# A change to a kernel

A Trainium2 kernel in raw Bass. Each change is traced through the code before it is run; then its result is given, and at the end why.

## The inputs

From the reference program:

~~~python
kernel_name = 'mk_adaln_attn_ffn_d1_seqx_r4_f3e687'
~~~

The reference program's inputs, by name, type and shape:

~~~text
x: float32 [4, 512, 512]
fside_BxSxS_0: float32 [4, 512, 512]
cond_512: float32 [4, 128]
L0_cond_w: float32 [512]
L0_cond_u: float32 [512]
L0_attn_Wq: float32 [512, 2048]
L0_attn_Wk: float32 [512, 2048]
L0_attn_Wv: float32 [512, 2048]
L0_attn_Wo: float32 [2048, 512]
L0_attn_betas: float32 [1, 16, 1, 128]
L0_cond2_w: float32 [512]
L0_cond2_u: float32 [512]
L0_ffn_W1: float32 [2048, 512]
L0_ffn_W2: float32 [512, 2048]
L0_ffn_W3: float32 [2048, 512]
~~~

## The kernel

This version passes the check below. Parts that the changes do not touch are left out, as marked.

~~~python
from contextlib import ExitStack
import concourse.bass as bass
from concourse import mybir
F32 = mybir.dt.float32
F32R = mybir.dt.float32r
ALU = mybir.AluOpType
ACT = mybir.ActivationFunctionType
AX_X = mybir.AxisListType.X
P = 128
NB = 4
T = 512
C = 512
NC = C // P
H = 16
SEG = 128
NSEG = T // SEG
NG = 8
NN = NB * NG
HID = 2048
SCALE = float(P) ** -0.5
RSQ = float(HID) ** -0.5
NEG = -3.0e38
NEAR_ONE = 1.0 - 2.0 ** -24
NRING = 6
VW = 144
NSTAGE = 4
class Passed:
    def __init__(self, e):
        self.e = e
        self.past = {}
    def wait_ge(self, sem, value):
        if value > self.past.get(sem.name, 0):
            self.past[sem.name] = value
            self.e.wait_ge(sem, value)
def seg(s):
    return slice(SEG * s, SEG * s + SEG)
TILES = [(i, b, c) for i, b, cs in ((0, 0, (0, 1, 2, 3)), (0, 1, (0, 1, 2, 3)), (1, 0, (0, 1, 2, 3)),
                                    (0, 2, (0, 1, 2, 3)), (1, 1, (0, 1)), (0, 3, (0, 1, 2, 3)), (1, 1, (2, 3)),
                                    (1, 2, (0, 1, 2, 3)), (1, 3, (0, 1, 2, 3))) for c in cs]
NT = len(TILES)
NA = 24
FIRSTS = [t for t, x in enumerate(TILES) if x[0] == 0]
SCAN = (("df", 1200), ("nf", 1200), ("er", 0), ("di", 80), ("ni", 80), ("db", 1200), ("mn", 420), ("nb", 1200),
        ("ek", 0), ("d2", 740), ("n2", 740), ("mu", 490), ("ekv", 0), ("d3", 690), ("eu", 0), ("rc0", 900),
        ("rc1", 900), ("euv", 0), ("rc2", 900), ("rc3", 900), ("oy", 740), ("yh", 0))
HADAMARD = (("load", 0), ("lv0", 1380), ("lv1", 1380), ("lv2", 1380), ("lv3", 1380), ("mult", 300), ("hi", 300),
            ("lo", 1250))
MODULATE = (("zload", 600), ("zsig", 600), ("t0", 690), ("t1", 690), ("t2", 690), ("t3", 690),
            ("z0", 0), ("z1", 0), ("z2", 0), ("z3", 0))
STEPS = [(name, t, cost) for t in range(4, NA) for name, cost in SCAN]
STEPS += [("hstart", 0, 3000)] + [(name, i - 1 if name == "mult" else i, cost) for i in range(8)
                                  for name, cost in HADAMARD if (name, i) != ("mult", 0)] + [("mult", 7, 300)]
STEPS += [(name, b, cost) for b in range(2) for name, cost in MODULATE]
NSLOT = 8
ROOM = (700, 1000, 1000, 1400, 900, 700, 900, 1000)
BURST_ROOM = (700, 900, 2200, 4500, 3600, 4800, 2900, 4400)
def is_burst(n):
    return n % 4 == 0 and n > 0
def shared_out():
    upto, at, left = {}, 0, 0
    for n in range(NN):
        for k in range(NSLOT):
            left = min(left, 0) + (BURST_ROOM if is_burst(n) else ROOM)[k]
            gate = k in (1, 2, 3)
            while at < len(STEPS) and left > 0:
                name, i, cost = STEPS[at]
                if name == "mult" and not gate:
                    break
                if name == "z0" and i == 1 and n < NN - 1:
                    break
                if name == "df" and TILES[i][:2] == (0, 2) and n < 7:
                    break
                if name == "df" and TILES[i][:2] == (0, 3) and n < 15:
                    break
                at += 1
                left -= cost
                if name == "mult":
                    break
            upto[n, k] = at
    return upto, at
UPTO, DONE = shared_out()
LATE = (("zload", 0), ("zsig", 0), ("zt", 690), ("zh", 0), ("zl", 690))
FSTEPS = [(name, t, cost) for t in range(NA, NT) for name, cost in SCAN + LATE]
FROOM = (1400, 1400, 1900, 1900)
LAST_ROOM = (3500, 3500, 3500, 3500)
def shared_out_ffn():
    upto, at, left = {}, 0, 0
    for u in range(17):
        for k in range(4):
            left = min(left, 0) + (FROOM if u else LAST_ROOM)[k]
            while at < len(FSTEPS) and left > 0:
                left -= FSTEPS[at][2]
                at += 1
            upto[u, k] = at
    assert at == len(FSTEPS)
    return upto
FUPTO = shared_out_ffn()
def weight_stream():
    stream = [("v", 0), ("k", 0), ("q", 0)]
    for n in range(NN):
        if n + 1 < NN:
            stream.append(("v", n + 1))
        if is_burst(n):
            stream += [("o", 8 * (n // 4 - 1) + i) for i in range(8)]
        if n + 1 < NN:
            stream += [("k", n + 1), ("q", n + 1)]
    stream += [("1", 0), ("3", 0)] + [("o", 8 * 7 + i) for i in range(8)] + [("2", 0)]
    for g in range(1, 2 * NG):
        stream += [("1", g), ("3", g), ("2", g)]
    return stream
STREAM = weight_stream()
PLACE = {x: i for i, x in enumerate(STREAM)}
NW = len(STREAM)
def places():
    slot, before, at = [], [], 0
    last = {}
    for i in range(NW):
        while STREAM[i][0] in "o2" and last.get(at % NRING) in (PLACE["1", 0], PLACE["3", 0]):
            at += 1
        slot.append(at % NRING)
        before.append(last.get(at % NRING, -1))
        last[at % NRING] = i
        at += 1
    return slot, before
SLOT, BEFORE = places()
def kept(i):
    kind, m = STREAM[i]
    return kind in "vkqo" and m < 8
def again(i):
    kind, m = STREAM[i]
    return kind in "vkqo" and m >= 8
def by_scalar(i):
    return STREAM[i][0] in "ovk132" or i < 3
SPLIT = [i for i in range(NW) if not again(i)]
NS = len(SPLIT)
SPLIT_NO = {i: k for k, i in enumerate(SPLIT)}
HI_A = [sum(2 for j in SPLIT if j < i and by_scalar(j)) for i in range(NW + 1)]
HI_P = [sum(2 for j in SPLIT if j < i and not by_scalar(j)) for i in range(NW + 1)]
def saves(slot, i):
    return sum(1 for j in range(i) if SLOT[j] == slot and kept(j))
def fetches(slot, i):
    return sum(1 for j in range(i) if SLOT[j] == slot and again(j))
def adaln_attn_ffn(nc, xT_d, fT_d, cond_d, wu_d, wq_d, wk_d, wv_d, wo_d, betas_d,
                   w1_d, w3_d, w2_d, ident_d, mask_d, had_d, out_d):
    beta_s = nc.dram_tensor("beta_s", [2, H, P], F32).ap()
    ratio_s = nc.dram_tensor("ratio_s", [NB, NC, P, T], F32).ap()
    x1_s = nc.dram_tensor("x1_s", [NB, P, NC, T], F32).ap()
    w2_s = nc.dram_tensor("w2_s", [8, P, 16, 64], F32).ap()
    high_s = {k: nc.dram_tensor(f"high_{k}", [8, P, 1024], F32).ap() for k in "vkqo"}
    low_s = {k: nc.dram_tensor(f"low_{k}", [8, P, 1024], F32).ap() for k in "vkqo"}
    weights_d = {"q": wq_d, "k": wk_d, "v": wv_d, "o": wo_d, "1": w1_d, "3": w3_d}
    with ExitStack() as ctx:
        def sb(stack, name, shape, dt=F32):
            return stack.enter_context(nc.sbuf_tensor(name, shape, dt))
        def sems(names):
            return [ctx.enter_context(nc.semaphore(n)) for n in names.split()]
        G = [ctx.enter_context(nc.psum_tensor(f"psG{i}", [P, 512], F32)) for i in range(2)]
        X = [ctx.enter_context(nc.psum_tensor(f"psX{i}", [P, 512], F32)) for i in range(2)]
        Y = [ctx.enter_context(nc.psum_tensor(f"psY{i}", [P, 512], F32)) for i in range(2)]
        Z = [ctx.enter_context(nc.psum_tensor(f"psZ{i}", [P, 512], F32)) for i in range(2)]
        yh = [sb(ctx, f"yh{i}", [P, NC, T], F32R) for i in range(2)]
        yl = [sb(ctx, f"yl{i}", [P, NC, T], F32R) for i in range(2)]
        wh = [sb(ctx, f"wh{i}", [P, 1024], F32R) for i in range(NRING)]
        wl = [sb(ctx, f"wl{i}", [P, 1024], F32R) for i in range(NRING)]
        stage = [sb(ctx, f"stage{i}", [P, 512]) for i in range(NSTAGE)]
        wu = sb(ctx, "wu", [P, 4, NC])
        ucut = sb(ctx, "ucut", [P, 2, NC])
        dec0 = sb(ctx, "dec0", [P, 2, NC])
        dec = sb(ctx, "dec", [P, NB, 2, NC])
        gain = sb(ctx, "gain", [P, NB, 2, NC])
        ends = sb(ctx, "ends", [P, 2, NB, 2, NC])
        last = sb(ctx, "last", [P, 2])
        tf = sb(ctx, "tf", [P, 4, NB])
        sb(ctx, "pad0", [P, 8])
        two = ExitStack()
        kx = [sb(two, f"kx{i}", [P, T]) for i in range(2)]
        EK, EKV, EU, EUV, NF, DF, ER, OY = (
            sb(two, n, [P, T]) for n in ("EK", "EKV", "EU", "EUV", "NF", "DF", "ER", "OY"))
        NBK = sb(two, "NBK", [P, T])
        DBK = sb(two, "DBK", [P, T])
        two.close()
        three = ExitStack()
        HA = [sb(three, f"HA{i}", [P, 1024]) for i in range(2)]
        HB, HO = (sb(three, n, [P, 1024]) for n in ("HB", "HO"))
        HH = sb(three, "HH", [P, 1024], F32R)
        HL = sb(three, "HL", [P, 1024], F32R)
        hadf = sb(three, "hadf", [P, P])
        had = sb(three, "had", [P, P], F32R)
        three.close()
        sg = [sb(ctx, f"sg{i}", [P, T]) for i in range(6)]
        rt = [sb(ctx, f"rt{i}", [P, T]) for i in range(2)]
        hh = [sb(ctx, "hh0", [P, 2, T], F32R)]
        hl = [sb(ctx, "hl0", [P, 2, T], F32R)]
        sb(ctx, "pad", [P, 512])
        one = ExitStack()
        xb = sb(one, "xb", [P, NC, T])
        ah = sb(one, "ah", [P, 16, 256], F32R)
        al = sb(one, "al", [P, 16, 256], F32R)
        qT = sb(one, "qT", [P, 2, T])
        kT = sb(one, "kT", [P, 2, T])
        sq = sb(one, "sq", [P, 2, T])
        sk = sb(one, "sk", [P, 2, T])
        v = [sb(one, f"v{i}", [P, NSEG, 2, VW]) for i in range(2)]
        vs = sb(one, "vs", [P, NSEG, 2, P])
        S = sb(one, "S", [P, 2, T])
        pT = sb(one, "pT", [P, 2, T])
        kn = sb(one, "kn", [P, 2, 3, P])
        t2 = sb(one, "t2", [P, 2, 3, P])
        mem = sb(one, "mem", [P, 2, VW])
        mem0 = sb(one, "mem0", [P, VW])
        delta = sb(one, "delta", [P, 2, VW])
        bet = sb(one, "bet", [P, 256])
        omb = sb(one, "omb", [P, 256])
        etmp = [sb(one, f"etmp{i}", [P, T]) for i in range(2)]
        ident = sb(one, "ident", [P, P])
        mask = sb(one, "mask", [P, P])
        st = sb(one, "st", [P, 4, 2, NSEG])
        rz = sb(one, "rz", [P, 2, 2])
        one.close()
        x = sb(ctx, "x", [P, 2, NC, T])
        zh2 = sb(ctx, "zh2", [P, NC, T], F32R)
        zl2 = sb(ctx, "zl2", [P, NC, T], F32R)
        zh3 = sb(ctx, "zh3", [P, NC, T], F32R)
        kx2 = [sb(ctx, f"kx2{i}", [P, T]) for i in range(2)]
        EK2, EKV2, EU2, EUV2, NF2, DF2, OY2, NBK2, DBK2 = (
            sb(ctx, n, [P, T]) for n in ("EK2", "EKV2", "EU2", "EUV2", "NF2", "DF2", "OY2", "NBK2", "DBK2"))
        sb(ctx, "pad2", [P, 576])
        hh += [sb(ctx, "hh1", [P, 2, T], F32R)]
        hl += [sb(ctx, "hl1", [P, 2, T], F32R)]
        zl3 = sb(ctx, "zl3", [P, NC, T], F32R)
        ZS = [sb(ctx, f"ZS{i}", [P, T]) for i in range(2)]
        zh = yh + [zh2, zh3]
        zl = yl + [zl2, zl3]
        d_cb, d_wu, d_bt, d_id, d_mk, d_om, d_be, d_had, d_ho = sems(
            "d_cb d_wu d_bt d_id d_mk d_om d_be d_had d_ho")
        d_b = sems("d_b0 d_b1")
        d_h = sems("d_h0 d_h1")
        d_o = sems("d_o0 d_o1")
        d_zs = sems("d_zs0 d_zs1")
        d_kx = sems("d_kx0 d_kx1")
        d_er = sems("d_er0 d_er1 d_er2 d_er3")
        d_w = sems("d_w0 d_w1 d_w2 d_w3")
        d_keep = sems("d_keep0 d_keep1 d_keep2 d_keep3 d_keep4 d_keep5")
        d_back = sems("d_back0 d_back1 d_back2 d_back3 d_back4 d_back5")
        d_xb = sems("d_xb0 d_xb1 d_xb2 d_xb3")
        d_x1 = sems("d_x10 d_x11 d_x12 d_x13")
        d_rs = sems("d_rs0 d_rs1 d_rs2 d_rs3")
        d_sg = sems("d_sg0 d_sg1 d_sg2 d_sg3")
        d_rt = sems("d_rt0 d_rt1")
        d_x = sems("d_xx0 d_xx1 d_xx2 d_xx3")
        pe_kt, pe_s, pe_u, pe_am, pe_pt, pe_pv, pe_at = sems("pe_kt pe_s pe_u pe_am pe_pt pe_pv pe_at")
        pe_v, pe_k, pe_q, pe_o, pe_h, pe_1, pe_3, pe_2 = sems("pe_v pe_k pe_q pe_o pe_h pe_1 pe_3 pe_2")
        a_c, a_bt, a_ek, a_eu, a_er, a_yh, a_wh = sems("a_c a_bt a_ek a_eu a_er a_yh a_wh")
        a_kn, a_p, a_v, a_kc, a_km, a_ke, a_qc, a_qm, a_qe, a_pt, a_at = sems(
            "a_kn a_p a_v a_kc a_km a_ke a_qc a_qm a_qe a_pt a_at")
        a_had, a_h, a_ho, a_zs, a_zh, a_f, a_hh = sems("a_had a_h a_ho a_zs a_zh a_f a_hh")
        v_c, v_bt, v_one, v_mn, v_mu, v_nf, v_nb, v_df, v_db, v_ni, v_n2, v_di, v_d2, v_d3, v_rc, v_oy = sems(
            "v_c v_bt v_one v_mn v_mu v_nf v_nb v_df v_db v_ni v_n2 v_di v_d2 v_d3 v_rc v_oy")
        v_mr, v_mx, v_mem, v_rz, v_dl, v_t2, v_rd, v_jn, v_al, v_sk, v_sq, v_v, v_xb = sems(
            "v_mr v_mx v_mem v_rz v_dl v_t2 v_rd v_jn v_al v_sk v_sq v_v v_xb")
        v_lv, v_hl, v_zt, v_zl, v_f1, v_f3, v_x = sems("v_lv v_hl v_zt v_zl v_f1 v_f3 v_x")
        p_wh, p_wl, p_ekv, p_euv, p_er, p_yl, p_vs, p_zl, p_hl = sems(
            "p_wh p_wl p_ekv p_euv p_er p_yl p_vs p_zl p_hl")
        def ring(i):
            return wh[SLOT[i]], wl[SLOT[i]]
        def wait_split(w, i):
            if again(i):
                w.wait_ge(d_back[SLOT[i]], 32 * fetches(SLOT[i], i + 1))
                return
            if by_scalar(i):
                w.wait_ge(a_wh, HI_A[i + 1])
            else:
                w.wait_ge(p_wh, HI_P[i + 1])
            w.wait_ge(p_wl, 2 * SPLIT_NO[i] + 2)
        def wait_used(w, i):
            if i < 0:
                return
            if kept(i):
                w.wait_ge(d_keep[SLOT[i]], 32 * saves(SLOT[i], i + 1))
            kind, m = STREAM[i]
            if kind == "v":
                w.wait_ge(pe_v, 2 * m + 2)
            elif kind == "k":
                w.wait_ge(pe_k, 2 * m + 2)
            elif kind == "q":
                w.wait_ge(pe_q, 2 * m + 2)
            elif kind == "o":
                w.wait_ge(pe_o, m + 1)
            elif kind == "1":
                w.wait_ge(pe_1, 4 * m + 4)
            elif kind == "3":
                w.wait_ge(pe_3, 4 * m + 4)
            else:
                w.wait_ge(pe_2, 8 * m + 8)
        def halves(i, half):
            s = stage[(2 * SPLIT_NO[i] + half) % NSTAGE]
            hi, lo = ring(i)
            if STREAM[i][0] == "2":
                return (hi[:, :].rearrange("p (a n d) -> p n a d", a=2, n=8)[:, 4 * half:4 * half + 4],
                        lo[:, :].rearrange("p (a n d) -> p n a d", a=2, n=8)[:, 4 * half:4 * half + 4],
                        s[:, :].rearrange("p (n a d) -> p n a d", n=4, a=2))
            return hi[:, 512 * half:512 * half + 512], lo[:, 512 * half:512 * half + 512], s[:, :]
        set2 = (NF2[:, :], DF2[:, :], NBK2[:, :], DBK2[:, :], EU2[:, :], EUV2[:, :])
        sets = [(NF[:, :], DF[:, :], NBK[:, :], DBK[:, :], EU[:, :], EUV[:, :]),
                (qT[:, 0, :], qT[:, 1, :], sq[:, 0, :], sq[:, 1, :], kT[:, 0, :], kT[:, 1, :])]
        ers = [ER[:, :], etmp[0][:, :], etmp[1][:, :], pT[:, 0, :]]
        def set_of(t):
            return set2 if t >= NA else sets[t % 2 if t < 4 else 0]
        def ek_of(t):
            return EK2 if t >= NA else EK
        def ekv_of(t):
            return EKV2 if t >= NA else EKV
        def kx_of(t):
            return (kx2 if t >= NA else kx)[t % 2]
        def oy_of(t):
            return OY2 if t >= NA else OY
        def after(t):
            return t + 1 if t + 1 != NA else NT
        def er_of(t):
            return ers[t] if t < 4 else ER[:, :]
        def er_count(t):
            return sum(1 for f in FIRSTS if f <= t)
        def er_sem(t):
            return (d_er[t], 16) if t < 4 else (d_er[0], 16 * (er_count(t) - 3))
        cb = S[:, 0, :]
        bt = S[0:H, 1, 0:P]
        ffn = [(NG * half + g, b) for half in range(2) for g in range(NG) for b in (2 * half, 2 * half + 1)]
        NU = len(ffn)
        downs = [Y[0], Y[1], Z[0], Z[1]]
        def bank_of(u, k):
            return ([X[0], X[1], G[0], G[1]] if u == 1 else [G[0], G[1], X[0], X[1]])[k]
        def hid(k):
            return sg[4 + k if k < 2 else k % 6]
        def wait_hid(w, k):
            if k >= 2:
                w.wait_ge(p_zl, 8)
            if k in (4, 5):
                w.wait_ge(p_hl, k - 3)
            elif k >= 8:
                w.wait_ge(p_hl, k - 5)
        def wait_attention(w):
            w.wait_ge(pe_at, 2 * NN)
            w.wait_ge(p_vs, 2 * NN)
            w.wait_ge(v_t2, 6 * NN)
        def tensor(e):
            w = Passed(e)
            def three(out, lh, ll, rh, rl, first, last, check=False):
                e.matmul(out, lh, rh, start=first, stop=False, skip_group_check=check)
                e.matmul(out, lh, rl, start=False, stop=False, skip_group_check=check)
                return e.matmul(out, ll, rh, start=False, stop=last, skip_group_check=check)
            def wait_y(b):
                w.wait_ge(a_yh, 4 * b + 4)
                w.wait_ge(p_yl, 4 * b + 4)
            def chunk(c):
                for kind, j in (("v", 0), ("v", 1), ("k", 0), ("k", 1), ("q", 0), ("q", 1)):
                    hi, lo = ring("vkq".index(kind))
                    wait_split(w, "vkq".index(kind))
                    w.wait_ge(a_yh, c + 1)
                    w.wait_ge(p_yl, c + 1)
                    if kind == "v":
                        for p in range(2):
                            rows = slice(256 * j + 128 * p, 256 * j + 128 * p + 128)
                            cols = slice(256 * c, 256 * c + 256)
                            m = three(G[j][:, 256 * p:256 * p + 256], yh[0][:, c, rows], yl[0][:, c, rows],
                                      hi[:, cols], lo[:, cols], c == 0 and p == 0, c == NC - 1, True)
                        if c == NC - 1:
                            m.then_inc(pe_v, 1)
                    else:
                        cols = slice(256 * c + 128 * j, 256 * c + 128 * j + 128)
                        m = three((X if kind == "k" else Y)[j][:, :], hi[:, cols], lo[:, cols], yh[0][:, c, :],
                                  yl[0][:, c, :], c == 0, c == NC - 1, True)
                        if c == NC - 1:
                            m.then_inc(pe_k if kind == "k" else pe_q, 1)
            def v_part(n, half, part):
                b, i = n // NG, PLACE["v", n]
                hi, lo = ring(i)
                if part == 0:
                    wait_split(w, i)
                    wait_y(b)
                    if n == 1:
                        w.wait_ge(v_v, half + 1)
                    else:
                        w.wait_ge(a_qm, 2 * (n - 1) + half + 1)
                rows = slice(256 * half + 128 * part, 256 * half + 128 * part + 128)
                for c in range(NC):
                    cols = slice(256 * c, 256 * c + 256)
                    m = three(G[half][:, 256 * part:256 * part + 256], yh[b % 2][:, c, rows], yl[b % 2][:, c, rows],
                              hi[:, cols], lo[:, cols], c == 0, c == NC - 1)
                if part == 1:
                    m.then_inc(pe_v, 1)
            def kq_part(n, kind, j, part):
                b, i = n // NG, PLACE[kind, n]
                hi, lo = ring(i)
                if part == 0:
                    wait_split(w, i)
                    if kind == "q":
                        w.wait_ge(a_km, 2 * n + j + 1)
                    elif is_burst(n - 1):
                        w.wait_ge(v_xb, 4 * ((n - 1) // 4 - 1) + j + 3)
                    else:
                        w.wait_ge(a_v, 2 * n + j - 1)
                for c in (0, 1) if part == 0 else (2, 3):
                    cols = slice(256 * c + 128 * j, 256 * c + 128 * j + 128)
                    m = three(G[j][:, :], hi[:, cols], lo[:, cols], yh[b % 2][:, c, :], yl[b % 2][:, c, :],
                              c == 0, c == NC - 1)
                if part == 1:
                    m.then_inc(pe_k if kind == "k" else pe_q, 1)
            def wo(m, dc):
                if dc == 0:
                    w.wait_ge(a_at, 8 * m + 8)
                    w.wait_ge(v_al, 8 * m + 8)
                if dc >= 2:
                    w.wait_ge(v_xb, 4 * m + dc - 1)
                elif m < 7:
                    w.wait_ge(a_v, 2 * (4 * m + 5) + dc - 1)
                else:
                    w.wait_ge(v_f3, 2)
                for half in range(2):
                    at = PLACE["o", 8 * m + 2 * dc + half]
                    hi, lo = ring(at)
# ... lines 421 to 426 left out
            def turn_k(n):
                w.wait_ge(d_id, 16)
                for j in range(2):
                    w.wait_ge(v_sk, 2 * n + j + 1)
                    if n == 0:
                        w.wait_ge(a_qm, j + 1)
                    else:
                        w.wait_ge(a_pt, 2 * (n - 1) + j + 1)
                    for s in range(3):
                        m = e.transpose(Y[j][:, seg(s)], sk[:, j, seg(s)], ident[:, :])
                    m.then_inc(pe_kt, 1)
            def scores(n):
                for j in range(2):
                    w.wait_ge(a_kc, 2 * n + j + 1)
                    w.wait_ge(a_qc, 2 * n + j + 1)
                    if n == 0:
                        w.wait_ge(a_km, j + 1)
                    else:
                        w.wait_ge(v_jn, 8 * (n - 1) + 7 + j)
                    for s in range(NSEG):
                        m = e.matmul(X[j][:, seg(s)], qT[:, j, seg(s)], kT[:, j, seg(s)], start=True, stop=True)
                    m.then_inc(pe_s, 1)
# ... lines 449 to 465 left out
            def recall(n, s):
                for j in range(2):
                    w.wait_ge(v_mem, 6 * n + 2 * (s - 1) + j + 1)
                    if s == 1:
                        w.wait_ge(v_sq, 2 * n + j + 1)
                    if s < 3:
                        e.matmul(Z[j][:, 0:129], sk[:, j, seg(s)], mem[:, j, 0:P + 1], start=True, stop=True)
                    e.matmul(Z[j][:, 129:258], sq[:, j, seg(s)], mem[:, j, 0:P + 1],
                             start=True, stop=True).then_inc(pe_am, 1)
            def turn_p(n):
                for j in range(2):
                    w.wait_ge(a_p, 2 * n + j + 1)
                    w.wait_ge(a_kn, 2 * n + j + 1)
                    w.wait_ge(v_al, 2 * (n - 1) + j + 1)
                    for s in range(NSEG):
                        m = e.transpose(Y[j][:, seg(s)], S[:, j, seg(s)], ident[:, :])
                    m.then_inc(pe_pt, 1)
            def pv(n):
                for j in range(2):
                    w.wait_ge(a_pt, 2 * n + j + 1)
                    w.wait_ge(a_ho, a_ho_now[0])
                    w.wait_ge(p_vs, 2 * n + 2)
                    w.wait_ge(v_mx, 2 * n + j + 1)
                    for s in range(NSEG):
                        m = e.matmul(X[j][:, seg(s)], pT[:, j, seg(s)], vs[:, s, j, :], start=True, stop=True)
                    m.then_inc(pe_pv, 1)
            def turn_att(n):
                for j in range(2):
                    w.wait_ge(v_jn, 8 * n + 7 + j)
                    if n + 1 < NN:
                        w.wait_ge(a_kn, 2 * (n + 1) + j + 1)
                    for s in range(NSEG):
                        m = e.transpose(Y[j][:, seg(s)], pT[:, j, seg(s)], ident[:, :])
                    m.then_inc(pe_at, 1)
            def hadamard(n, i):
                w.wait_ge(a_had, 1)
                w.wait_ge(a_h, i + 1)
                w.wait_ge(v_hl, i + 1)
                for j in range(2):
                    w.wait_ge(v_mr, 2 * n + j + 1)
                    w.wait_ge(a_ho, 2 * i)
                    cut = slice(512 * j, 512 * j + 512)
                    e.matmul(X[j][:, :], had[:, :], HH[:, cut], start=True, stop=False)
                    e.matmul(X[j][:, :], had[:, :], HL[:, cut], start=False, stop=True).then_inc(pe_h, 1)
                a_ho_now[0] = 2 * i + 2
            a_ho_now = [0]
            at = [0]
            def behind(n, k):
                for name, i, _ in STEPS[at[0]:UPTO[n, k]]:
                    if name == "mult":
                        hadamard(n, i)
                at[0] = UPTO[n, k]
# ... lines 518 to 635 left out
        def vector(e):
            w = Passed(e)
            at = [4 * 0]
            def mn(t):
                if t >= NT:
                    return
                w.wait_ge(d_kx[t % 2], 16 * (t // 2 + 1))
                w.wait_ge(v_df, t)
                w.wait_ge(p_ekv, t)
                if t == NA:
                    wait_attention(w)
                e.tensor_scalar(ek_of(t)[:, :], kx_of(t)[:, :], 30.0, None, ALU.min).then_inc(v_mn, 1)
            def mu(t):
                if t >= NT:
                    return
                i, b, c = TILES[t]
                w.wait_ge(d_kx[t % 2], 16 * (t // 2 + 1))
                w.wait_ge(v_c, 6)
                w.wait_ge(v_n2, t if t >= 4 else t - 1)
                w.wait_ge(v_d2, t if t >= 4 else t - 1)
                e.tensor_scalar(set_of(t)[4], kx_of(t)[:, :], ucut[:, i, c:c + 1], None,
                                ALU.min).then_inc(v_mu, 1)
# ... lines 658 to 730 left out
            def low_w2(i):
                w.wait_ge(a_h, i + 1)
                w.wait_ge(pe_h, 2 * i)
                e.tensor_tensor(HL[:, :], HA[i % 2][:, :], HH[:, :], ALU.subtract).then_inc(v_hl, 1)
            def z_times(b, c):
                w.wait_ge(a_zs, 4 * b + c + 1)
                w.wait_ge(d_rt[c % 2], 16 * (2 * b + c // 2 + 1))
                e.tensor_tensor(sg[c][:, :], sg[c][:, :], rt[c % 2][:, :], ALU.mult).then_inc(v_zt, 1)
            def behind(n, k):
                for name, i, _ in STEPS[at[0]:UPTO[n, k]]:
                    if name[:2] == "lv":
                        level(i, int(name[2]))
                    elif name == "lo":
                        low_w2(i)
                    elif name in ("t0", "t1", "t2", "t3"):
                        z_times(i, int(name[1]))
                    elif name in ("nf", "nb", "df", "db", "mn", "mu", "ni", "n2", "di", "d2", "d3", "rc0", "rc1",
                                  "rc2", "rc3", "oy"):
                        scan(i, name)
                at[0] = UPTO[n, k]
            def z_late(t, name):
                _, b, c = TILES[t]
                if name == "zt":
                    w.wait_ge(v_oy, t + 1)
                    w.wait_ge(a_zs, 4 * b + c + 1)
                    e.tensor_tensor(ZS[t % 2][:, :], ZS[t % 2][:, :], OY2[:, :], ALU.mult).then_inc(v_zt, 1)
                elif name == "zl":
                    w.wait_ge(a_zh, 4 * b + c + 1)
                    e.tensor_tensor(zl[b][:, c, :], ZS[t % 2][:, :], zh[b][:, c, :], ALU.subtract).then_inc(v_zl, 1)
            def behind_ffn(u, k):
                for name, t, _ in FSTEPS[late[0]:FUPTO.get((u, k), late[0])]:
                    if name in ("zt", "zl"):
                        z_late(t, name)
                    elif name not in ("er", "ek", "ekv", "eu", "euv", "yh", "zload", "zsig", "zh"):
                        scan(t, name)
                late[0] = FUPTO.get((u, k), late[0])
# ... lines 767 to 780 left out
            def memory(n, s):
                for j in range(2):
                    w.wait_ge(pe_u, 6 * n + 2 * s + j + 1)
                    if s == 0:
                        w.wait_ge(v_one, 1)
                        w.wait_ge(pe_am, 6 * (n - 1) + 4 + j + 1)
                    else:
                        w.wait_ge(v_mem, 6 * n + 2 * (s - 1) + j + 1)
                    e.tensor_tensor(mem[:, j, 0:P + 1], Z[j][:, 258:387],
                                    mem0[:, 0:P + 1] if s == 0 else mem[:, j, 0:P + 1],
                                    ALU.add).then_inc(v_mem, 1)
# ... lines 792 to 807 left out
            def sums(n):
                w.wait_ge(a_p, 2 * n + 2)
                e.reciprocal(st[:, 3, :, :], st[:, 2, :, :]).then_inc(v_rd, 1)
            def join(n, s):
                for j in range(2):
                    w.wait_ge(pe_pv, 2 * n + j + 1)
                    w.wait_ge(v_rd, n + 1)
                    if s == 0:
                        e.tensor_scalar(pT[:, j, seg(0)], X[j][:, seg(0)], st[:, 3, j, 0:1], None,
                                        ALU.mult).then_inc(v_jn, 1)
                    else:
                        w.wait_ge(v_t2, 6 * n + 2 * (s - 1) + j + 1)
                        e.scalar_tensor_tensor(pT[:, j, seg(s)], X[j][:, seg(s)], st[:, 3, j, s:s + 1],
                                               t2[:, j, s - 1, :], ALU.mult, ALU.add).then_inc(v_jn, 1)
            def low_att(n):
                for j in range(2):
                    h = 2 * (n % 4) + j
                    w.wait_ge(a_at, 2 * n + j + 1)
                    e.tensor_tensor(al[:, :, 32 * h:32 * h + 32], Y[j][:, :].rearrange("p (s j) -> p j s", j=16),
                                    ah[:, :, 32 * h:32 * h + 32], ALU.subtract).then_inc(v_al, 1)
            def sigma(n, kind, j):
                src, dst = (kT, sk) if kind == "k" else (qT, sq)
                w.wait_ge(a_kc if kind == "k" else a_qc, 2 * n + j + 1)
                w.wait_ge(a_ke if kind == "k" else a_qe, 2 * n + j + 1)
                if kind == "k":
                    w.wait_ge(pe_am, 6 * (n - 1) + 2 + j + 1)
                else:
                    w.wait_ge(pe_am, 6 * (n - 1) + 4 + j + 1)
                e.scalar_tensor_tensor(dst[:, j, :], src[:, j, :], 1.0, etmp[j][:, :], ALU.add,
                                       ALU.max).then_inc(v_sk if kind == "k" else v_sq, 1)
            def add_wo(m, dc):
                b, half = m // 2, m % 2
                w.wait_ge(pe_o, 8 * m + 2 * dc + 2)
                w.wait_ge(d_xb[b], 16 if b == 0 else 64)
                src = G[dc % 2][:, 0:256].rearrange("p (h s r) -> p h s r", h=8, s=4)
                dst = xb[:, dc, :].rearrange("p (s h r) -> p h s r", s=4, h=16)[:, 8 * half:8 * half + 8]
                e.tensor_tensor(dst, dst, src, ALU.add).then_inc(v_xb, 1)
            def gate(u, j, kind, bank):
                k = 2 * u + j
                if kind == "1":
                    w.wait_ge(a_f, k + 1)
                    e.tensor_tensor(hid(k)[:, :], bank[:, :],
                                    hid(k)[:, :], ALU.mult).then_inc(v_f1, 1)
                else:
                    w.wait_ge(pe_3, k + 1)
                    w.wait_ge(v_f1, k + 1)
                    e.tensor_tensor(hid(k)[:, :], bank[:, :],
                                    hid(k)[:, :], ALU.mult).then_inc(v_f3, 1)
# ... lines 856 to 871 left out
            def gains():
                w.wait_ge(v_c, 10)
                flat = [t.rearrange("p b i c -> p (b i c)") for t in (dec[:, :, :, :], gain[:, :, :, :],
                                                                      ends[:, 0, :, :, :], ends[:, 1, :, :, :])]
                e.tensor_scalar(flat[1], flat[0], -1.0, 1.0, ALU.mult, ALU.add).then_inc(v_c, 1)
                w.wait_ge(v_c, 11)
                e.scalar_tensor_tensor(flat[1], flat[0], 1.0, flat[1], ALU.add, ALU.mult).then_inc(v_c, 1)
                w.wait_ge(v_c, 12)
                e.reciprocal(flat[3], flat[1]).then_inc(v_c, 1)
                w.wait_ge(v_c, 13)
                e.tensor_tensor(flat[2], flat[0], flat[3], ALU.mult).then_inc(v_c, 1)
            HEAD = ("di", "db", "mn", "ni", "nb", "d2", "n2", "mu")
            TAIL = ("d3", "rc0", "rc1", "rc2", "rc3", "oy")
# ... lines 885 to 998 left out
        def wait_oy_free(w, t):
            if t == 0:
                return
            i, b, c = TILES[t - 1]
            if i == 0:
                w.wait_ge(a_yh, er_count(t - 1))
                w.wait_ge(p_yl, er_count(t - 1))
            elif t - 1 < NA:
                w.wait_ge(d_rs[b], 16 * (c + 1))
            else:
                w.wait_ge(v_zt, 4 * b + c + 1)
        def scalar(e):
# ... lines 1011 to 1013 left out
            def split_hi(upto):
                while split[0] < min(upto, NW):
                    i = split[0]
                    split[0] += 1
                    if again(i) or not by_scalar(i):
                        continue
                    wait_used(w, BEFORE[i])
                    for half in range(2):
                        L = 2 * SPLIT_NO[i] + half
                        hi, lo, raw = halves(i, half)
                        w.wait_ge(d_w[L % NSTAGE], 16 * (L // NSTAGE + 1))
                        e.activation(hi, raw, ACT.Copy).then_inc(a_wh, 1)
            def exp_k(t):
                if t < NT:
                    w.wait_ge(v_mn, t + 1)
                    e.activation(ek_of(t)[:, :], ek_of(t)[:, :], ACT.Exp).then_inc(a_ek, 1)
            def exp_u(t):
                if t < NT:
                    i, b, c = TILES[t]
                    eu = set_of(t)[4]
                    w.wait_ge(v_mu, t + 1)
                    e.activation(eu, eu, ACT.Exp, bias=wu[:, 2 * i + 1, c:c + 1]).then_inc(a_eu, 1)
            def exp_r(t):
                if TILES[t][0] == 0:
                    sem, value = er_sem(t)
                    w.wait_ge(sem, value)
                    e.activation(er_of(t), er_of(t), ACT.Exp, scale=-1.0).then_inc(a_er, 1)
            def load_k(t):
                if 2 <= t < NT:
                    _, b, c = TILES[t]
                    w.wait_ge(p_ekv, t - 1)
                    w.wait_ge(p_euv, t - 1)
                    if t >= NA:
                        wait_attention(w)
                    e.dma_start(kx_of(t)[:, :], fT_d[b, :, c, :]).then_inc(d_kx[t % 2], 16)
            def load_r(t):
                after = [f for f in FIRSTS if f > t]
                if TILES[t][0] == 0 and after and t > 2:
                    _, b, c = TILES[after[0]]
                    w.wait_ge(v_d3, t + 1)
                    e.dma_start(ER[:, :], xT_d[b, :, c, :]).then_inc(d_er[0], 16)
            def high_y(t):
                i, b, c = TILES[t]
                if i == 0:
                    w.wait_ge(v_oy, t + 1)
                    if b >= 2:
                        w.wait_ge(pe_q, 2 * NG * (b - 1))
                    e.activation(yh[b % 2][:, c, :], OY[:, :], ACT.Copy).then_inc(a_yh, 1)
            def high_w2(i):
                if i == 0:
                    w.wait_ge(d_had, 16)
                    e.activation(had[:, :], hadf[:, :], ACT.Copy).then_inc(a_had, 1)
                w.wait_ge(v_lv, 8 * i + 8)
                w.wait_ge(pe_h, 2 * i)
                e.activation(HH[:, :], HA[i % 2][:, :], ACT.Copy).then_inc(a_h, 1)
            def load_w2(i):
                if i < 7:
                    w.wait_ge(v_hl, i)
                    if i == 0:
                        w.wait_ge(v_oy, NA)
                        w.wait_ge(a_yh, 16)
                        w.wait_ge(p_yl, 16)
                        w.wait_ge(d_rs[1], 64)
                    e.dma_start(HA[(i + 1) % 2][:, :], w2_d[i + 1].rearrange("p a d -> p (a d)")).then_inc(
                        d_h[(i + 1) % 2], 16)
            def out_w2(i):
                for j in range(2):
                    cut = slice(512 * j, 512 * j + 512)
                    w.wait_ge(pe_h, 2 * i + j + 1)
                    w.wait_ge(d_ho, 16 * i)
                    e.activation(HO[:, cut], X[j][:, :], ACT.Copy, scale=RSQ).then_inc(a_ho, 1)
            def z_sigmoid(b):
                for c in range(NC):
                    w.wait_ge(d_sg[c], 16 * (b + 1))
                    e.activation(sg[c][:, :], sg[c][:, :], ACT.Sigmoid).then_inc(a_zs, 1)
            def z_high(b, c):
                w.wait_ge(v_zt, 4 * b + c + 1)
                w.wait_ge(pe_q, 2 * NG * (3 + b))
                e.activation(zh[b][:, c, :], sg[c][:, :], ACT.Copy).then_inc(a_zh, 1)
# ... lines 1093 to 1136 left out
            def copy_kq(n, kind, j, bank):
                w.wait_ge(pe_k if kind == "k" else pe_q, 2 * n + j + 1)
                w.wait_ge(pe_s, 2 * (n - 1) + j + 1)
                e.activation((kT if kind == "k" else qT)[:, j, :], bank[:, :], ACT.Copy).then_inc(
                    a_kc if kind == "k" else a_qc, 1)
            def exp_kq(n, kind, j, bank):
                if kind == "k":
                    w.wait_ge(v_sq, 2 * (n - 1) + j + 1)
                else:
                    w.wait_ge(v_sk, 2 * n + j + 1)
                e.activation(etmp[j][:, :], bank[:, :], ACT.Relu, scale=-1.0).then_inc(
                    a_km if kind == "k" else a_qm, 1)
                w.wait_ge(a_km if kind == "k" else a_qm, 2 * n + j + 1)
                e.activation(etmp[j][:, :], etmp[j][:, :], ACT.Exp, scale=-1.0).then_inc(
                    a_ke if kind == "k" else a_qe, 1)
            def copy_v(n, h):
                w.wait_ge(pe_v, 2 * n + h + 1)
                w.wait_ge(pe_u, 6 * (n - 2) + 6)
                w.wait_ge(p_vs, 2 * (n - 1))
                e.activation(v[n % 2][:, 2 * h:2 * h + 2, :, 0:P],
                             G[h][:, :].rearrange("p (t h d) -> p t h d", t=2, h=2), ACT.Copy).then_inc(a_v, 1)
            def copy_kn(n):
                for j in range(2):
                    w.wait_ge(pe_kt, 2 * n + j + 1)
                    w.wait_ge(pe_u, 6 * (n - 1) + 4 + j + 1)
                    e.activation(kn[:, j, :, :], Y[j][:, 0:384].rearrange("p (s k) -> p s k", s=3),
                                 ACT.Copy).then_inc(a_kn, 1)
            def exp_s(n, j):
                w.wait_ge(v_mx, 2 * n + j + 1)
                w.wait_ge(v_rd, n)
                for s in range(NSEG):
                    m = e.activation(S[:, j, seg(s)], S[:, j, seg(s)], ACT.Exp, bias=st[:, 1, j, s:s + 1],
                                     scale=SCALE, accum_out=st[:, 2, j, s:s + 1])
                m.then_inc(a_p, 1)
            def copy_pt(n):
                for j in range(2):
                    w.wait_ge(pe_pt, 2 * n + j + 1)
                    w.wait_ge(pe_at, 2 * (n - 1) + j + 1)
                    e.activation(pT[:, j, :], Y[j][:, :], ACT.Copy).then_inc(a_pt, 1)
            def high_att(n):
                for j in range(2):
                    h = 2 * (n % 4) + j
                    w.wait_ge(pe_at, 2 * n + j + 1)
                    w.wait_ge(pe_o, 8 * (n // 4))
                    e.activation(ah[:, :, 32 * h:32 * h + 32], Y[j][:, :].rearrange("p (s j) -> p j s", j=16),
                                 ACT.Copy).then_inc(a_at, 1)
            def load_beta(n):
                g = n % NG
                w.wait_ge(d_b[0], 16)
                w.wait_ge(v_t2, 6 * n)
                e.dma_start(bet[:, :], beta_s[0, 2 * g:2 * g + 2, :].rearrange("(o h) d -> o (h d)", o=1).to_broadcast(
                    [P, 256])).then_inc(d_be, 16)
            def load_ombeta(n):
                g = n % NG
                w.wait_ge(d_b[1], 16)
                w.wait_ge(p_vs, 2 * n)
                e.dma_start(omb[:, :], beta_s[1, 2 * g:2 * g + 2, :].rearrange("(o h) d -> o (h d)", o=1).to_broadcast(
                    [P, 256])).then_inc(d_om, 16)
            def keep_x1(b):
                w.wait_ge(v_xb, 8 * b + 8)
                for dc in range(NC):
                    e.dma_start(x1_s[b, :, dc, :], xb[:, dc, :]).then_inc(d_x1[b], 16)
            def sigmoid(u, j, bank):
                k = 2 * u + j
                w.wait_ge(pe_1, k + 1)
                wait_hid(w, k)
                e.activation(hid(k)[:, :], bank[:, :], ACT.Sigmoid).then_inc(a_f, 1)
            def high_h(u, j):
                k = 2 * u + j
                w.wait_ge(v_f3, k + 1)
                w.wait_ge(pe_2, 4 * (u - 1))
                if u == 1:
                    wait_attention(w)
                e.activation(hh[u % 2][:, j, :], hid(k)[:, :], ACT.Copy).then_inc(a_hh, 1)
# ... lines 1211 to 1340 left out
        def gpsimd(e):
# ... lines 1342 to 1344 left out
            def split_w(upto):
                while split[0] < min(upto, NW):
# ... lines 1347 to 1351 left out
                    for half in range(2):
                        L = 2 * SPLIT_NO[i] + half
# ... lines 1354 to 1361 left out
            def ekv(t):
                if t < NT:
                    w.wait_ge(a_ek, t + 1)
                    w.wait_ge(v_nf, t)
                    e.tensor_tensor(ekv_of(t)[:, :], ek_of(t)[:, :], kx_of(t)[:, :], ALU.mult).then_inc(p_ekv, 1)
            def euv(t):
                if t < NT:
                    w.wait_ge(a_eu, t + 1)
                    w.wait_ge(v_n2, t if t >= 4 else t - 1)
                    eu, ev = set_of(t)[4:6]
                    e.tensor_tensor(ev, eu, kx_of(t)[:, :], ALU.mult).then_inc(p_euv, 1)
            def one_more(t):
                if TILES[t][0] == 0:
                    er = er_of(t)
                    w.wait_ge(a_er, er_count(t))
                    e.tensor_scalar(er, er, 1.0, 1.0, ALU.mult, ALU.add).then_inc(p_er, 1)
            def low_y(t):
                i, b, c = TILES[t]
                if i == 0:
                    w.wait_ge(a_yh, er_count(t))
                    e.tensor_tensor(yl[b % 2][:, c, :], OY[:, :], yh[b % 2][:, c, :], ALU.subtract).then_inc(p_yl, 1)
            def z_low(b, c):
                w.wait_ge(a_zh, 4 * b + c + 1)
                e.tensor_tensor(zl[b][:, c, :], sg[c][:, :], zh[b][:, c, :], ALU.subtract).then_inc(p_zl, 1)
# ... lines 1386 to 1398 left out
            def behind_ffn(u, k):
                for name, t, _ in FSTEPS[late[0]:FUPTO.get((u, k), late[0])]:
                    if name == "ekv":
                        ekv(t + 1)
                    elif name == "euv":
                        euv(t + 1)
                late[0] = FUPTO.get((u, k), late[0])
            late = [0]
            def scale_v(n):
                for j in range(2):
                    if n == 0:
                        w.wait_ge(v_v, 2)
                    else:
                        w.wait_ge(a_v, 2 * n)
                    w.wait_ge(d_om, 16 * (n + 1))
                    w.wait_ge(pe_pv, 2 * n)
                    e.tensor_tensor(vs[:, :, j, :], v[n % 2][:, :, j, 0:P],
                                    omb[:, 128 * j:128 * j + 128].rearrange("p (a d) -> p a d", a=1).to_broadcast(
                                        [P, NSEG, P]), ALU.mult).then_inc(p_vs, 1)
            def low_h(u, j):
                k = 2 * u + j
                w.wait_ge(a_hh, k + 1)
                e.tensor_tensor(hl[u % 2][:, j, :], hid(k)[:, :], hh[u % 2][:, j, :], ALU.subtract).then_inc(p_hl, 1)
# ... lines 1422 to 1490 left out
        def sync(e):
# ... lines 1492 to 1495 left out
            def load_half(i, half):
                kind, m = STREAM[i]
                L = 2 * SPLIT_NO[i] + half
# ... lines 1499 to 1527 left out
            def keep(upto):
                while save[0] < min(upto, NW):
                    i = save[0]
                    save[0] += 1
                    if kept(i):
                        kind, m = STREAM[i]
                        wait_split(w, i)
                        hi, lo = ring(i)
                        e.dma_start(high_s[kind][m], hi[:, :].bitcast(F32)).then_inc(d_keep[SLOT[i]], 16)
                        e.dma_start(low_s[kind][m], lo[:, :].bitcast(F32)).then_inc(d_keep[SLOT[i]], 16)
            def ratio(b, c):
                w.wait_ge(v_zt, 4 * b + c - 1)
                e.dma_start(rt[c % 2][:, :], ratio_s[b, c]).then_inc(d_rt[c % 2], 16)
            def z_load(b):
                w.wait_ge(d_rs[b], 64)
                w.wait_ge(d_x1[b], 64)
                w.wait_ge(d_ho, 16 * 8)
                w.wait_ge(p_zl, 4 * b)
                for c in range(NC):
                    e.dma_start(sg[c][:, :], x1_s[b, :, c, :]).then_inc(d_sg[c], 16)
                for c in range(NC):
                    ratio(b, c)
# ... lines 1550 to 1568 left out
            def fetch_x(b):
                w.wait_ge(d_x1[b - 1], 64)
                for dc in range(NC):
                    e.dma_start(xb[:, dc, :], xT_d[b, :, dc, :]).then_inc(d_xb[b], 16)
# ... lines 1573 to 1620 left out
            def load_x(b):
                w.wait_ge(d_x1[b], 64)
                if b >= 2:
                    w.wait_ge(d_o[b % 2], 64)
                else:
                    w.wait_ge(v_xb, 32)
                    w.wait_ge(d_x1[3], 64)
                e.dma_start(x[:, b % 2, :, :], x1_s[b]).then_inc(d_x[b], 16)
            def behind_ffn(u, k):
                for name, t, _ in FSTEPS[late[0]:FUPTO.get((u, k), late[0])]:
                    if name == "zload":
                        _, b, c = TILES[t]
                        w.wait_ge(d_x1[b], 64)
                        w.wait_ge(v_xb, 32)
                        w.wait_ge(v_zl, t - NA - 1)
                        e.dma_start(ZS[t % 2][:, :], x1_s[b, :, c, :]).then_inc(d_zs[t % 2], 16)
                late[0] = FUPTO.get((u, k), late[0])
# ... lines 1638 to 1667 left out
_OUT = (NB, P, NC, T)
def kernel(x, fside_BxSxS_0, cond_512, L0_cond_w, L0_cond_u, L0_attn_Wq, L0_attn_Wk, L0_attn_Wv, L0_attn_Wo,
# ... lines 1670 to 1673 left out
    def fresh(a):
        return np.ascontiguousarray(a)
    def channels(a):
        a = np.asarray(a).reshape(NB, T, NC, P)
        return fresh(a.transpose(0, 3, 2, 1))
    def columns(w):
        a = np.asarray(w).reshape(NC, P, NG, 256)
        return fresh(a.transpose(2, 1, 0, 3)).reshape(NG, P, 2, 512)
# ... lines 1682 to 1699 left out
    args = [nc.dram_tensor("in_" + k, list(a.shape), F32, kind="ExternalInput").ap() for k, a in arrays.items()]
    args.append(nc.dram_tensor("out_0", list(_OUT), F32, kind="ExternalOutput").ap())
# ... lines 1702 to 1706 left out
~~~

## The check

Each version is built for the chip and then run in the instruction-level simulator with its race detector on. The run must end, and the outputs must be finite and agree with the reference within bounds. A version can fail by a data race, a semaphore race, a deadlock, NaN or inf, wrong values, a read of memory that it has not written, or a refusal by the build. The simulator fills memory that was never written with NaN and refuses most reads of bytes that still belong to an earlier tile.

## Change 1, to the kernel above

~~~diff
--- before.py
+++ after.py
@@ -160,8 +160,10 @@
         Z = [ctx.enter_context(nc.psum_tensor(f"psZ{i}", [P, 512], F32)) for i in range(2)]
         yh = [sb(ctx, f"yh{i}", [P, NC, T], F32R) for i in range(2)]
         yl = [sb(ctx, f"yl{i}", [P, NC, T], F32R) for i in range(2)]
+        sb(ctx, "pad3", [P, 8])
         wh = [sb(ctx, f"wh{i}", [P, 1024], F32R) for i in range(NRING)]
         wl = [sb(ctx, f"wl{i}", [P, 1024], F32R) for i in range(NRING)]
+        sb(ctx, "pad4", [P, 8])
         stage = [sb(ctx, f"stage{i}", [P, 512]) for i in range(NSTAGE)]
         wu = sb(ctx, "wu", [P, 4, NC])
         ucut = sb(ctx, "ucut", [P, 2, NC])
@@ -194,8 +196,10 @@
         sb(ctx, "pad", [P, 512])
         one = ExitStack()
         xb = sb(one, "xb", [P, NC, T])
+        sb(one, "pad5", [P, 8])
         ah = sb(one, "ah", [P, 16, 256], F32R)
         al = sb(one, "al", [P, 16, 256], F32R)
+        sb(one, "pad6", [P, 8])
         qT = sb(one, "qT", [P, 2, T])
         kT = sb(one, "kT", [P, 2, T])
         sq = sb(one, "sq", [P, 2, T])
@@ -217,6 +221,7 @@
         st = sb(one, "st", [P, 4, 2, NSEG])
         rz = sb(one, "rz", [P, 2, 2])
         one.close()
+        sb(ctx, "pad7", [P, 16])
         x = sb(ctx, "x", [P, 2, NC, T])
         zh2 = sb(ctx, "zh2", [P, NC, T], F32R)
         zl2 = sb(ctx, "zl2", [P, NC, T], F32R)
~~~

### Trace

1. The diff adds only unused SBUF tensors, in order.
   - `pad3` [P, 8] (32 bytes per partition) goes between `yl` and `wh`.
   - `pad4` (32) goes between `wl` and `stage`.
   - In stack `one`, `pad5` (32) goes between `xb` and `ah`, and `pad6` (32) between `al` and `qT`.
   - `pad7` [P, 16] (64) comes after `one.close()`, before `x`.
   - No semaphore, PSUM bank or instruction changes.

2. `pad3` and `pad4` precede every overlay, because stacks `two` and `three` open later. `two` holds 12×2048 = 24576 bytes. `three` holds 24576 + 1024 = 25600. The tensors laid over both are `sg` 12288, `rt` 4096, `hh0` and `hl0` 8192, and `pad` 2048, in all 26624. All three groups start at the same address, now 64 bytes higher, so their mutual overlaps are unchanged. `wh` moves by 32 bytes, and the Trainium skill's page on SBUF asks only for element alignment, 4 bytes here.

3. Byte offsets in `one`, from its base, after the change: `xb` 0–8192, `pad5` to 8224, `ah` to 24608, `al` to 40992, `pad6` to 41024, `qT` to 45120, `kT` 49216, `sq` 53312, `sk` 57408, `v0` 62016, `v1` 66624, `vs` 70720, `S` 74816, `pT` 78912, `kn` 81984, `t2` 85056.

4. The later tenants of those bytes: `pad7` 0–64, `x` 64–16448, `zh2` to 24640, `zl2` to 32832, `zh3` to 41024, `kx2` to 45120, `EK2`/`EKV2` 49216, `EU2`/`EUV2` 53312, `NF2`/`DF2` 57408, then `OY2` onward. From `qT`/`kx2` onward both sides moved by 64, so those pairs coincide as before. The new overlaps are below 41024: `x[:, 0]` (64–8256) now touches `ah` at 8224–8256, and `zh2[:, 3, :]` (22592–24640) touches `al` at 24608–24640.

5. Can `load_x(0)` overwrite `ah` while `wo` still reads it? For b < 2 it waits `w.wait_ge(v_xb, 32)` and `w.wait_ge(d_x1[3], 64)`. The 32nd `v_xb` is `add_wo(7, 3)`, which waits `pe_o` 8·7 + 6 + 2 = 64, the last output projection. `wo(7)` itself waits `a_at` 64 and `v_al` 64, so the writers are ordered too. The second wait covers the stores that read `xb`. For b = 2 the same addresses sit behind `d_o`. Those bytes are free in time.

6. Can the high half written to `zh2[:, 3, :]` hit `al[:, 0, 0:8]` early? The producers of `zh2` are tiles 24–27, b = 2. In sync's `behind_ffn`, each `zload` waits `w.wait_ge(v_xb, 32)`, then loads `ZS`. `zt` waits `a_zs` and `v_oy`, and its `v_zt` feeds the high half. The scalar's late high-half lines are left out; in the step order LATE it comes after `zt`, so it likely waits for `v_zt`. In `z_late`, `zt` reads the loaded `ZS`, so the chain passes through `v_xb` 32 and hence `pe_o` 64. An earlier `al` write by `low_att` is counted in `v_al` 64, awaited by `wo(7)`. The new 32-byte overlap therefore has the same protection that the `ah` overlap of `zh2` needs.

7. `zl2` at 24640–32832 stays inside `al`, and its writer `zl` follows `a_zh`. `zh3` runs from 32832 through the end of `al` and `pad6` to 41024, exactly where `qT` starts, so it does not reach `qT`. `kx2` loads call `wait_attention`.

8. Does anything read a pad? No name is bound to any of them, so no unwritten byte is read. `xb`, `ah` and `al` keep their names and writers.

9. Space per partition: `yh`/`yl` 32768, ring 49152, `stage` 8192, sum 90112. Small tensors `wu` to `pad0`: 64+32+32+128+128+256+8+64+32 = 744. Next come the two new pads 64 and the overlay 26624. Stack `one` runs through `etmp` 94080, `ident`/`mask` 95104, `st` 95232, `rz` 95248. The total is 212792. The other tail ends at `ZS`, 86336, which is smaller. The SBUF page puts usable space at about 208 KiB, leaving almost nothing to spare. Rounding `last` and `rz` to 32 bytes adds about 40. It fits, but narrowly; the printed lines do not show rounding or builder-owned constants.

10. The forecast is a pass. The riskiest new access is the write of `zh2[:, 3, :]` over `al`, closed by `w.wait_ge(v_xb, 32)` in front of `zload`. The residual doubt is the build refusing on space, with almost nothing to spare.

Verdict before the run: it passes the check (chance of passing: 83 in 100).

### Result

The version passed the check. It also gave the right result on a Trainium2 chip.

## Why change 1 passed

A near version failed with a data race:

~~~text
RaceCondition: Single-core race (core 0)
READ(al) without proper synchronization with prior op WRITE(kx20) that updates d_kx0 to 208, but this READ only waited on d_kx0 >= 192. The prior op is SDMA packets on HWDGE queue of Activation (qActDynamicHW) engines 0,1,2,3,4,5,6,7,8,9,10,11,12,13,14,15 (#117 on engine 0).
Prior Instruction I-18357 : ACT DMACopy wait:S[p_euv]>=23 out=[dt.float32@kx20_set:[[512, 128], [1, 512]]] in=[dt.float32@in_fT_set+524288:[[2048, 128], [1, 512]]] queue=qActDynamicHW mode=Copy oob_is_err=True cce_op=AluOpType.bypass single_packet=False ant_dge_precooked=True  update:S[d_kx0]+=16
[cut]
~~~

From that version to this one:

~~~diff
--- before.py
+++ after.py
@@ -222,4 +222,5 @@
         rz = sb(one, "rz", [P, 2, 2])
         one.close()
+        sb(ctx, "pad7", [P, 16])
         x = sb(ctx, "x", [P, 2, NC, T])
         zh2 = sb(ctx, "zh2", [P, NC, T], F32R)
~~~

The place most easily broken is the boundary between `al` and `kx2`. `pad5` and `pad6` move `qT` up by 64 bytes and `al` by 32, so `al` occupies 24608–40992 from the base of stack `one` and `qT` starts at 41024. The line `sb(ctx, "pad7", [P, 16])` moves the later tenants by the same 64 bytes, so `kx2` also starts at 41024, past the end of `al`.

Without `pad7`, `kx2` would start at 40960 and cover the last 32 bytes of `al` in each partition. The message names that pair: `kx20` written, `al` read. Its `p_euv` wait of 23 and `d_kx0` update to 208 both fit `load_k(24)`, since 24 − 1 = 23 and 16·13 = 208.

That load calls `wait_attention`, which waits `pe_at`, `p_vs` and `v_t2` but not `pe_o`. The attention is then finished, but the last output projection may still be reading `al`. The reader is likely a matmul of `wo(7)`; the cut message does not name it.

The deciding rule comes from code and message: `load_k`'s waits do not order it after readers of `al`, so the two must not share bytes.

The trace in hindsight. The forecast was right. Step 4 decided it: `kx2` and `qT` both moved by 64 and still coincide, and step 7 adds that `zh3` stops at 41024. The trace did not observe that `wait_attention` lacks `pe_o`, so step 10 ranked `zh2` over `al` as riskiest, whereas the near version failed at `kx2` over `al`. The recount gives the same offsets and 212792 bytes in step 9. Step 6 rested partly on the left-out late high-half lines, and step 9 on unseen rounding. The pass settles the space doubt, and the chip run gave the right result.

To carry over. When padding is inserted into one of two overlaid SBUF stacks, recompute both address lists and check, for each pair that newly shares bytes, that the later writer's waits cover the earlier buffer's last reader. Here a wait for the attention's end did not cover the output projection.
